# Reordering of the setup phase: context evacuation split over two engines, mask counts moved one key group earlier, value units reordered, and the output-weight split moved into the first pass

A Trainium2 kernel in raw Bass, reviewed for correctness before it was run.

## The reference

~~~python
import numpy as np
import jax
import jax.numpy as jnp
def _softmax(x, axis=-1):
    return jax.nn.softmax(x, axis=axis)
def _gelu(x):
    return jax.nn.gelu(x, approximate=True)
def _silu(x):
    return jax.nn.silu(x)
def _sigmoid(x):
    return jax.nn.sigmoid(x)
def _layernorm(x, axis=-1, eps=1e-05):
    m = jnp.mean(x, axis=axis, keepdims=True)
    v = jnp.var(x, axis=axis, keepdims=True)
    return (x - m) / jnp.sqrt(v + eps)
def _scatter_add(tgt, idx, src, axis=0):
    return tgt.at[idx].add(src)
def _segment_sum(src, seg, n):
    return jax.ops.segment_sum(src, seg, n)
kernel_name = 'mk_xattn_seq_d1_seqx_r2_ce3723'
def setup_inputs(seed: int=0):
    np.random.seed(seed)
    _w = jnp.asarray
    def _rec_inputs():
        import jax
        import jax.numpy as jnp
        _rk = jax.random.key(seed)
        x = -0.000296 + 1 * jax.random.normal(jax.random.fold_in(_rk, 1), (2, 2048, 640), jnp.float32)
        _lenS = 2048 - jax.random.randint(jax.random.fold_in(_rk, 7), (2,), 0, max(1, 2048 // 4) + 1, jnp.int32)
        _lenS2 = 154 - jax.random.randint(jax.random.fold_in(_rk, 8), (2,), 0, max(1, 154 // 4) + 1, jnp.int32)
        _ctx_2048P = jax.random.normal(jax.random.fold_in(_rk, 11), (2, 16, 1024), jnp.float32)
        _ctx_2048c = jax.random.dirichlet(jax.random.fold_in(_rk, 511), 0.3 * jnp.ones((16,), jnp.float32), (2, 154))
        _ctx_2048t = jnp.einsum('bsk,bkd->bsd', _ctx_2048c, _ctx_2048P)
        _ctx_2048t = _ctx_2048t * jax.lax.rsqrt(jnp.mean(jnp.square(_ctx_2048t)) + 1e-12) * 0.953939
        ctx_2048 = 0.00118529 + 0.99962 * (_ctx_2048t + 0.3 * jax.random.normal(jax.random.fold_in(_rk, 611), (2, 154, 1024), jnp.float32))
        fside_Bx4x4_0 = jax.random.uniform(jax.random.fold_in(_rk, 12), (2, 4, 4), jnp.float32, 0.0, 0.981965)
        return (x, ctx_2048, fside_Bx4x4_0)
    x, ctx_2048, fside_Bx4x4_0 = _rec_inputs()
    def _L0_xattn_setup():
        import jax, jax.numpy as jnp
        import numpy as np
        HEADS = 20
        NUM_IP_TOKENS = 4
        NUM_DUMMY_TOKENS = 4
        IP_SCALE = 1.0
        ASPECT_RATIO = 1.0
        NEG = -10000.0
        def _grid_hw(seq_len, aspect_ratio):
            width = int((seq_len / aspect_ratio) ** 0.5)
            height = seq_len // width
            while width * height != seq_len:
                if width * height < seq_len:
                    width += 1
                else:
                    width -= 1
                height = seq_len // width
            return (height, width)
        def _sdpa(q, k, v, mask=None):
            dh = q.shape[-1]
            scores = jnp.einsum('bhqd,bhkd->bhqk', q, k) / jnp.sqrt(jnp.asarray(dh, q.dtype))
            if mask is not None:
                scores = scores + mask
            probs = jax.nn.softmax(scores, axis=-1)
            return jnp.einsum('bhqk,bhkd->bhqd', probs, v)
        def _split_heads(x, heads):
            b, l, d = x.shape
            return x.reshape(b, l, heads, d // heads).transpose(0, 2, 1, 3)
        def _merge_heads(x):
            b, h, l, dh = x.shape
            return x.transpose(0, 2, 1, 3).reshape(b, l, h * dh)
        def _ip_mask(bbox, batch_size, seq_len, dtype):
            M = bbox.shape[1]
            height, width = _grid_hw(seq_len, ASPECT_RATIO)
            x = jnp.linspace(0.0, 1.0, width, dtype=dtype)
            y = jnp.linspace(0.0, 1.0, height, dtype=dtype)
            yg, xg = jnp.meshgrid(y, x, indexing='ij')
            xg = xg.reshape(-1)
            yg = yg.reshape(-1)
            x1, y1, x2, y2 = (bbox[..., 0:1], bbox[..., 1:2], bbox[..., 2:3], bbox[..., 3:4])
            inside = (xg >= x1) & (xg <= x2) & (yg >= y1) & (yg <= y2)
            ip_mask = jnp.where(inside, 0.0, NEG).astype(dtype)
            ip_mask = jnp.transpose(ip_mask, (0, 2, 1))[:, None]
            ip_mask = jnp.repeat(ip_mask, NUM_IP_TOKENS // M, axis=-1)
            dummy = jnp.where(jnp.any(inside, axis=1), NEG, 0.0).astype(dtype)
            dummy = jnp.repeat(dummy[:, None, :, None], NUM_DUMMY_TOKENS, axis=-1)
            return jnp.concatenate([dummy, ip_mask], axis=-1)
        key = jax.random.key(seed)
        ks = jax.random.split(key, 12)
        B, S, D, C = (4, 2048, 640, 1024)
        text_len, M = (77, 4)
        hidden_states = jax.random.normal(ks[0], (B, S, D), jnp.float32)
        encoder_hidden_states = jax.random.normal(ks[1], (B, text_len + NUM_IP_TOKENS + NUM_DUMMY_TOKENS, C), jnp.float32)
        p1 = jax.random.uniform(ks[2], (B, M, 2), jnp.float32)
        p2 = jax.random.uniform(ks[3], (B, M, 2), jnp.float32)
        bbox = jnp.concatenate([jnp.minimum(p1, p2), jnp.maximum(p1, p2)], axis=-1)
        s = 0.02
        w_q = jax.random.normal(ks[4], (D, D), jnp.float32) * s
        w_k = jax.random.normal(ks[5], (C, D), jnp.float32) * s
        w_v = jax.random.normal(ks[6], (C, D), jnp.float32) * s
        w_k_ip = jax.random.normal(ks[7], (C, D), jnp.float32) * s
        w_v_ip = jax.random.normal(ks[8], (C, D), jnp.float32) * s
        w_out = jax.random.normal(ks[9], (D, D), jnp.float32) * s
        b_out = jnp.zeros((D,), jnp.float32)
        return {'hidden_states': hidden_states, 'encoder_hidden_states': encoder_hidden_states, 'bbox': bbox, 'w_q': w_q, 'w_k': w_k, 'w_v': w_v, 'w_k_ip': w_k_ip, 'w_v_ip': w_v_ip, 'w_out': w_out, 'b_out': b_out}
    _L0_xattn_all = _L0_xattn_setup()
    _L0_xattn_in = {k: v for k, v in _L0_xattn_all.items() if k in ('w_q', 'w_k', 'w_v', 'w_k_ip', 'w_v_ip', 'w_out', 'b_out')}
    del _L0_xattn_all
    return {'x': x, 'ctx_2048': ctx_2048, 'fside_Bx4x4_0': fside_Bx4x4_0, 'L0_xattn_w_q': _L0_xattn_in['w_q'], 'L0_xattn_w_k': _L0_xattn_in['w_k'], 'L0_xattn_w_v': _L0_xattn_in['w_v'], 'L0_xattn_w_k_ip': _L0_xattn_in['w_k_ip'], 'L0_xattn_w_v_ip': _L0_xattn_in['w_v_ip'], 'L0_xattn_w_out': _L0_xattn_in['w_out'], 'L0_xattn_b_out': _L0_xattn_in['b_out']}
def reference(x, ctx_2048, fside_Bx4x4_0, L0_xattn_w_q, L0_xattn_w_k, L0_xattn_w_v, L0_xattn_w_k_ip, L0_xattn_w_v_ip, L0_xattn_w_out, L0_xattn_b_out):
    import jax
    import jax.numpy as jnp
    def _L0_xattn_ref(hidden_states, encoder_hidden_states, bbox, w_q, w_k, w_v, w_k_ip, w_v_ip, w_out, b_out):
        import jax, jax.numpy as jnp
        import numpy as np
        HEADS = 20
        NUM_IP_TOKENS = 4
        NUM_DUMMY_TOKENS = 4
        IP_SCALE = 1.0
        ASPECT_RATIO = 1.0
        NEG = -10000.0
        def _grid_hw(seq_len, aspect_ratio):
            width = int((seq_len / aspect_ratio) ** 0.5)
            height = seq_len // width
            while width * height != seq_len:
                if width * height < seq_len:
                    width += 1
                else:
                    width -= 1
                height = seq_len // width
            return (height, width)
        def _sdpa(q, k, v, mask=None):
            dh = q.shape[-1]
            scores = jnp.einsum('bhqd,bhkd->bhqk', q, k) / jnp.sqrt(jnp.asarray(dh, q.dtype))
            if mask is not None:
                scores = scores + mask
            probs = jax.nn.softmax(scores, axis=-1)
            return jnp.einsum('bhqk,bhkd->bhqd', probs, v)
        def _split_heads(x, heads):
            b, l, d = x.shape
            return x.reshape(b, l, heads, d // heads).transpose(0, 2, 1, 3)
        def _merge_heads(x):
            b, h, l, dh = x.shape
            return x.transpose(0, 2, 1, 3).reshape(b, l, h * dh)
        def _ip_mask(bbox, batch_size, seq_len, dtype):
            M = bbox.shape[1]
            height, width = _grid_hw(seq_len, ASPECT_RATIO)
            x = jnp.linspace(0.0, 1.0, width, dtype=dtype)
            y = jnp.linspace(0.0, 1.0, height, dtype=dtype)
            yg, xg = jnp.meshgrid(y, x, indexing='ij')
            xg = xg.reshape(-1)
            yg = yg.reshape(-1)
            x1, y1, x2, y2 = (bbox[..., 0:1], bbox[..., 1:2], bbox[..., 2:3], bbox[..., 3:4])
            inside = (xg >= x1) & (xg <= x2) & (yg >= y1) & (yg <= y2)
            ip_mask = jnp.where(inside, 0.0, NEG).astype(dtype)
            ip_mask = jnp.transpose(ip_mask, (0, 2, 1))[:, None]
            ip_mask = jnp.repeat(ip_mask, NUM_IP_TOKENS // M, axis=-1)
            dummy = jnp.where(jnp.any(inside, axis=1), NEG, 0.0).astype(dtype)
            dummy = jnp.repeat(dummy[:, None, :, None], NUM_DUMMY_TOKENS, axis=-1)
            return jnp.concatenate([dummy, ip_mask], axis=-1)
        B, S, D = hidden_states.shape
        residual = hidden_states
        end_pos = encoder_hidden_states.shape[1] - (NUM_IP_TOKENS + NUM_DUMMY_TOKENS)
        text = encoder_hidden_states[:, :end_pos]
        ip_h = encoder_hidden_states[:, end_pos:]
        q = _split_heads(hidden_states @ w_q, HEADS)
        k = _split_heads(text @ w_k, HEADS)
        v = _split_heads(text @ w_v, HEADS)
        out_text = _sdpa(q, k, v)
        out_text = _merge_heads(out_text)
        mask_ip = _ip_mask(bbox, B, S, hidden_states.dtype)
        k_ip = _split_heads(ip_h @ w_k_ip, HEADS)
        v_ip = _split_heads(ip_h @ w_v_ip, HEADS)
        out_ip = _merge_heads(_sdpa(q, k_ip, v_ip, mask=mask_ip))
        out = out_text + IP_SCALE * out_ip
        out = out @ w_out + b_out
        out = out + residual
        return out
    x = _L0_xattn_ref(x, ctx_2048, fside_Bx4x4_0, L0_xattn_w_q, L0_xattn_w_k, L0_xattn_w_v, L0_xattn_w_k_ip, L0_xattn_w_v_ip, L0_xattn_w_out, L0_xattn_b_out)
    return x
_drawn_inputs = setup_inputs
def setup_inputs(seed=0):
    import zlib
    import numpy as np
    out = dict(_drawn_inputs(seed))
    spreads = {'L0_xattn_b_out': (0.0, 0.1)}
    factors = {'L0_xattn_w_k': 3.015}
    for name, (base, spread) in spreads.items():
        noise = np.random.default_rng([zlib.crc32(name.encode()), seed]).standard_normal(out[name].shape)
        drawn = base * np.exp(spread * noise) if base else spread * noise
        out[name] = jnp.asarray(drawn.astype(out[name].dtype))
    for name, factor in factors.items():
        out[name] = (out[name] * factor).astype(out[name].dtype)
    return out
~~~

## The kernel before

This version passed the check below.

Parts that the change does not touch are left out, as marked.

~~~python
from contextlib import ExitStack
import numpy as np
import concourse.bass as bass
from concourse import mybir
F32 = mybir.dt.float32
F32R = mybir.dt.float32r
BF16 = mybir.dt.bfloat16
ALU = mybir.AluOpType
ACT = mybir.ActivationFunctionType
AX_X = mybir.AxisListType.X
P = 128
BATCHES, SEQ, D = 2, 2048, 640
CTX, CTX_D = 154, 1024
HEADS, DH = 20, 32
IP = 8
DUMMIES = 4
TEXT = CTX - IP
REM = TEXT - P
TAIL = REM + IP
NEG = -10000.0
SCALE = float(np.float32(1.0) / np.sqrt(np.float32(DH)))
KC = D // P
CC = CTX_D // P
GROUPS = HEADS // 4
QB = 256
QT = QB // P
BLOCKS = BATCHES * SEQ // QB
PER_BATCH = BLOCKS // BATCHES
VW = DH + 1
HALF = D // 2
ROW_MASK, ROW_MAX = 96, 104
STACK = 120
GRID_W, GRID_H = 64, 32
SET_A, SET_B = (0, 1, 2), (3, 4)
FRONT, BACK, NEXT = "front", "back", "next"
STEPS = [
# ... lines 37 to 41 left out
    (BACK, "ST", 3, 0), (BACK, "ST", 3, 1), (BACK, "PV", 2, 0), (BACK, "ST", 3, 2), (BACK, "PV", 2, 1),
    (BACK, "ST", 4, 0), (BACK, "ST", 4, 1), (BACK, "PV", 3, 0), (BACK, "ST", 4, 2), (BACK, "PV", 3, 1),
    (NEXT, "X", 0), (BACK, "PV", 4, 0), (BACK, "PV", 4, 1), (FRONT, "S", 0, 0), (NEXT, "X", 1), (FRONT, "S", 0, 1),
    (BACK, "AT", 0), (FRONT, "S", 1, 0), (BACK, "AT", 1), (BACK, "O", 0, 0), (FRONT, "S", 1, 1), (NEXT, "X", 2),
    (BACK, "O", 0, 1), (FRONT, "S", 2, 0), (BACK, "O", 1, 0), (FRONT, "S", 2, 1), (BACK, "O", 1, 1),
]
X_CHUNKS = ((0, 2), (2, 4), (4, 5))
NX = len(X_CHUNKS)
AT_CHUNKS = ((0, 4), (4, 5))
V_UNITS = [(keys, c0, c1) for keys in ("ip", "batch 0", "rest", "batch 1") for c0, c1 in ((0, 512), (512, D))]
V_PLACES = {("X", 0): (0, 1), ("S", 1, 0): (2, 3), ("S", 2, 0): (4, 5), None: (6, 7)}
COUNTS = {1: (0, 3), 2: (3, 6), 3: (6, 8)}
GENERAL = {"X": 1, "AUX": 1, "Q": 1}
SCORES = {"S": 2}
def uses(stage, table):
    return sum(table.get(s[1], 0) for s in STEPS if s[0] == stage)
GEN_F, GEN_B, GEN_N = (uses(stage, GENERAL) for stage in (FRONT, BACK, NEXT))
SC_F, SC_B = uses(FRONT, SCORES), uses(BACK, SCORES)
GEN_ALL = GEN_F + GEN_B + GEN_N
class Iteration:
    def __init__(self, t, stages, front_batch, back_batch):
        self.t, self.stages = t, stages
        self.front, self.back, self.next = (stage in stages for stage in (FRONT, BACK, NEXT))
        self.batch = {FRONT: front_batch, BACK: back_batch, NEXT: None}
        if isinstance(t, int) and t == 0:
            self.gen0, self.sc0 = GEN_N, 0
        else:
            self.gen0, self.sc0 = t * GEN_ALL + (GEN_N - GEN_B), t * (SC_F + SC_B) - SC_B
            if isinstance(t, int) and t == BLOCKS:
                self.gen0 -= GEN_N
        self.parity = (self.gen0 if isinstance(t, int) else GEN_N - GEN_B) % 2
# ... lines 73 to 92 left out
def attention_kernel(nc, x, ctx, boxes, wq, wk, wv, wk_ip, wv_ip, wo, b_out,
# ... lines 94 to 96 left out
    mask_dram = nc.dram_tensor("mask_scratch", (IP, BATCHES * SEQ), F32, kind="Internal").ap()
    with ExitStack() as stack:
        def sb(name, shape, dt=F32, where=stack):
            return where.enter_context(nc.sbuf_tensor(name, shape, dt))
        def sem(name):
            return stack.enter_context(nc.semaphore(name))
# ... lines 103 to 117 left out
        with ExitStack() as setup:
# ... lines 119 to 127 left out
            with ExitStack() as first:
                row_raw = sb("row_raw", [STACK - ROW_MASK, 4 * CTX], where=first)
                row_consts = sb("row_consts", [STACK - ROW_MASK, 4 * CTX], F32R, first)
            v_rest = sb("v_rest", [BATCHES * REM, D], where=setup)
            v_rest_ip = sb("v_rest_ip", [BATCHES * IP, D], where=setup)
        w_v_ip = wo_raw[:, 0:CC, :]
        inside = wo_raw[0:9, CC:2 * KC, :].bitcast(BF16).rearrange("p a b -> p (a b)")[:, 0:SEQ]
        k_hi, k_lo = (k_tail[i][:].rearrange("p h k -> p (h k)")[:, 0:GROUPS * BATCHES * CTX]
                      .rearrange("p (g b k) -> p g b k", g=GROUPS, b=BATCHES) for i in range(2))
        xt_hi, xt_lo = sb("xt_hi", [P, KC, QB], F32R), sb("xt_lo", [P, KC, QB], F32R)
        q_hi, q_lo = sb("q_hi", [P, GROUPS, QB], F32R), sb("q_lo", [P, GROUPS, QB], F32R)
        q_stack = sb("q_stack", [P, HEADS, QB], F32R)
# ... lines 140 to 143 left out
        o_both = sb("o_both", [P, QT, 8, DH])
        attn = sb("attn", [P, QT, D])
        bias = sb("bias", [P, D])
        x_res = sb("x_res", [P, QT, D])
        at_hi, at_lo = sb("at_hi", [P, QT, D], F32R), sb("at_lo", [P, QT, D], F32R)
        out_sb = sb("out_sb", [P, QT, D])
        bank = [stack.enter_context(nc.psum_tensor(f"bank{i}", [P, 512], F32)) for i in range(8)]
        general, scores, scores_t, product = bank[0:2], bank[2:4], bank[4:6], bank[6:8]
        s_ident, s_ctx, s_grid, s_rows = sem("ident_in"), sem("ctx_in"), sem("grid_in"), sem("stack_rows_in")
        s_row_raw, s_row_consts = sem("row_consts_in"), sem("row_consts_ready")
        s_wk = [sem(f"wk_in{g}") for g in range(GROUPS)]
        s_wv, s_wv_ip, s_wq, s_wo = sem("wv_in"), sem("wv_ip_in"), sem("wq_in"), sem("wo_in")
        s_ones, s_bias, s_fill, s_ktail_zero = sem("ones_in"), sem("bias_in"), sem("filled"), sem("k_tail_zero")
        s_ctx_tr, s_ctx_t = sem("ctx_transposed"), sem("ctx_t_ready")
        s_kp, s_khi, s_klo = sem("k_product"), sem("k_hi_ready"), sem("k_lo_ready")
        s_kst = [sem(f"k_stack{b}_in") for b in range(BATCHES)]
        s_vp, s_vc, s_vt, s_ktail = sem("v_product"), sem("v_copied"), sem("v_tail_in"), sem("k_tail_ready")
        s_wsplit_hi, s_wsplit = sem("w_hi_ready"), sem("w_lo_ready")
        s_msk, s_cnt, s_mval = sem("mask_chain"), sem("mask_counts"), sem("mask_values")
        x_loaded, xt_ready, xh_done = sem("x_loaded"), sem("x_transposed"), sem("xt_hi_ready")
        gen_freed = sem("general_bank_freed")
        q_ready, qh_done = sem("q_product"), sem("q_hi_ready")
        stack_in = [sem("stack_a_in"), sem("stack_b_in")]
        s_ready, s_freed = sem("scores_ready"), sem("maxima_taken")
        split_hi, split_done = sem("max_hi_ready"), [sem("max_a_split"), sem("max_b_split")]
        aux_ready, aux_in = sem("maxima_transposed"), [sem("aux_a_in"), sem("aux_b_in")]
        st_ready, exp_done = sem("scores_t_ready"), sem("exp_done")
        pv_ready, recip_done, norm_done, att_done = sem("pv_ready"), sem("recip_done"), sem("normalised"), sem("attn_ready")
        at_ready, ah_done, al_done = sem("attn_transposed"), sem("at_hi_ready"), sem("at_lo_ready")
        o_ready, out_done = sem("out_product"), sem("out_ready")
        stored = sem("dram_stored")
        xr_loaded, xr_ready = sem("x_res_loaded"), sem("x_res_biased")
        STACK_PARTS = ((0, "hi"), (32, "lo"), (64, "hi"))
        K_PARTS = ((0, k_hi), (32, k_hi), (64, k_lo))
        N_STACK_DMAS = 4 * len(STACK_PARTS) + 1
# ... lines 179 to 186 left out
        def _(sp):
            sp.dma_start(ctx_main[:], ctx[:, 0:P, :].rearrange("b p c -> p b c")).then_inc(s_ctx, 16)
            sp.dma_start(ident[:], c_ident).then_inc(s_ident, 16)
            for b in range(BATCHES):
                sp.dma_start(ctx_rest[REM * b:REM * (b + 1), :], ctx[b, P:TEXT, :]).then_inc(s_ctx, 16)
                o = BATCHES * REM + IP * b
                sp.dma_start(ctx_rest[o:o + IP, :], ctx[b, TEXT:CTX, :]).then_inc(s_ctx, 16)
            sp.dma_start(small[0:8, 0:4], boxes.rearrange("b m c -> (b m) c")).then_inc(s_grid, 16)
            sp.dma_start(small[0:8, 8:8 + GRID_W + GRID_H], c_grid).then_inc(s_grid, 16)
# ... lines 196 to 204 left out
            sp.wait_ge(s_row_consts, 1)
            for b in range(BATCHES):
                sp.dma_start(k_stack[b][ROW_MASK:STACK, :, :].bitcast(F32).rearrange("p (g j) k -> p g (j k)", j=4),
                             row_consts[:].bitcast(F32).unsqueeze(1).to_broadcast([STACK - ROW_MASK, GROUPS, 4 * CTX])
                             ).then_inc(s_rows, 16)
                sp.dma_start(v_tail[b][:], c_ones.unsqueeze(1).to_broadcast([P, GROUPS, 8 * VW])).then_inc(s_ones, 16)
            for g in range(GROUPS):
                sp.wait_ge(s_kp, g + 1)
                sp.dma_start(w_kv[:, :, P * g:P * (g + 1)], column_group(wv, g)).then_inc(s_wv, 16)
                if g in (2, 3):
                    b = g - 2
                    sp.wait_ge(s_mval, 4 * (b + 1))
                    sp.dma_start(mask_dram[:, b * SEQ:(b + 1) * SEQ], mask[:]).then_inc(stored, 16)
            def keys_to_stack(b):
                for row, src in K_PARTS:
                    for j in range(4):
                        sp.dma_start(k_stack[b][row:row + DH, j:HEADS:4, :].bitcast(F32),
                                     src[DH * j:DH * (j + 1), :, b, :].bitcast(F32)).then_inc(s_kst[b], 16)
            def rest_of_setup():
                keys_to_stack(1)
                sp.wait_ge(s_vp, 2)
                sp.dma_start(wo_raw[:, KC:2 * KC, :], wo.rearrange("(c p) n -> p c n", p=P)).then_inc(s_wo, 16)
                sp.wait_ge(s_ones, 16 * BATCHES)
                sp.wait_ge(s_vc, 6)
                for b in range(BATCHES):
                    for j in range(4):
                        r = 32 * j
                        sp.dma_start(v_tail[b][r:r + REM, :, VW * j:VW * j + DH],
                                     v_rest[REM * b:REM * (b + 1), :].rearrange("p (g j d) -> p g j d", j=4, d=DH)[:, :, j, :]
                                     ).then_inc(s_vt, 16)
                        sp.dma_start(v_tail[b][r + REM:r + TAIL, :, VW * (4 + j):VW * (4 + j) + DH],
                                     v_rest_ip[IP * b:IP * (b + 1), :].rearrange("p (g j d) -> p g j d", j=4, d=DH)[:, :, j, :]
                                     ).then_inc(s_vt, 16)
                sp.wait_ge(s_vp, len(V_UNITS))
                sp.dma_start(bias[:], b_out.rearrange("(a n) -> a n", a=1).to_broadcast([P, D])).then_inc(s_bias, 16)
            def body(it):
                t = it.t
                for n, groups in enumerate((SET_A, SET_B)):
                    if it.back:
                        sp.wait_ge(gen_freed, it.gen_after("AUX", n))
                        for i, g in enumerate(groups):
                            src = aux_rows[n][16 * i:16 * (i + 1), :].bitcast(F32).unsqueeze(1).to_broadcast([16, 4, QB])
                            sp.dma_start(q_stack[ROW_MAX:STACK, 4 * g:4 * g + 4, :].bitcast(F32), src
                                         ).then_inc(aux_in[n], 16)
                    if n == 0 and it.next:
                        sp.wait_ge(xt_ready, t * NX + NX)
                        sp.dma_start(x_in[:], x_rows[bass.ds(t * QB + QB, QB), :].rearrange("(a p) d -> p a d", p=P)
# ... lines 252 to 259 left out
                for n, groups in enumerate((SET_A, SET_B)):
                    g0, g1 = groups[0], groups[-1] + 1
                    if it.front:
                        sp.wait_ge(gen_freed, it.gen_after("Q", g1 - 1))
                        if it.back:
                            sp.wait_ge(st_ready, 15 * t - 15 + 3 * g1)
                        for row, part in STACK_PARTS:
# ... lines 267 to 271 left out
                        sp.dma_start(q_stack[ROW_MASK:ROW_MAX, 4 * g0:4 * g1, :].bitcast(F32), src
                                     ).then_inc(stack_in[n], 16)
                if not it.back:
                    rest_of_setup()
                if it.back:
                    for qt in range(QT):
                        sp.wait_ge(out_done, t * 4 - 4 + 2 * qt + 2)
                        sp.dma_start(out_rows[bass.ds(t * QB - QB + qt * P, P), :], out_sb[:, qt, :]).then_inc(stored, 16)
            iterations(sp, body)
            sp.wait_ge(stored, 16 * (BATCHES + QT * BLOCKS))
        @block.gpsimd
        def _(pool):
            nc.gpsimd.memset(max_parts[0][:].bitcast(mybir.dt.uint32), 0).then_inc(s_fill, 1)
            for b in range(BATCHES):
                nc.gpsimd.memset(v_main[b][:], 1.0).then_inc(s_fill, 1)
            for b in range(BATCHES):
                pool.wait_ge(s_kst[b], 16 * 12)
            for b in range(BATCHES):
                nc.gpsimd.memset(k_tail[b][:].bitcast(mybir.dt.uint32), 0).then_inc(s_ktail_zero, 1)
            pool.wait_ge(s_bias, 16)
            def body(it):
                t = it.t
                for stage, kind, args, gen, sc in it.steps():
                    if kind == "PV":
                        g, qt = args
                        if (g, qt) == (3, 0):
                            pool.wait_ge(xr_loaded, t * 16)
                            nc.gpsimd.tensor_tensor(x_res[:], x_res[:], bias[:].unsqueeze(1).to_broadcast([P, QT, D]),
                                                    ALU.add).then_inc(xr_ready, 1)
                        pool.wait_ge(norm_done, t * 10 - 10 + 2 * g + qt + 1)
                        nc.gpsimd.tensor_tensor(attn[:, qt, P * g:P * (g + 1)].rearrange("p (h d) -> p h d", d=DH),
                                                o_both[:, qt, 0:4, :], o_both[:, qt, 4:8, :], ALU.add
                                                ).then_inc(att_done, 1)
            iterations(pool, body)
        @block.scalar
        def _(act):
            for g in range(GROUPS):
                act.wait_ge(s_kp, g + 1)
                ps = k_bank(g)
                nc.scalar.activation(k_hi[:, g, :, 0:TEXT],
                                     ps[:, 0:BATCHES * TEXT].rearrange("p (b k) -> p b k", b=BATCHES),
                                     ACT.Copy, scale=SCALE).then_inc(s_khi, 1)
                nc.scalar.activation(k_hi[:, g, :, TEXT:CTX],
                                     ps[:, BATCHES * TEXT:BATCHES * CTX].rearrange("p (b k) -> p b k", b=BATCHES),
                                     ACT.Copy, scale=SCALE).then_inc(s_khi, 1)
                if g == 2:
                    act.wait_ge(s_wq, 16)
                    nc.scalar.activation(wq_hi[:], wq_raw[:], ACT.Copy).then_inc(s_wsplit_hi, 1)
            def copy_values(units):
                for n in units:
                    keys, c0, c1 = V_UNITS[n]
                    act.wait_ge(s_vp, n + 1)
                    src = v_bank(n)[:, 0:c1 - c0]
                    if keys in ("ip", "rest"):
                        dst = v_rest_ip if keys == "ip" else v_rest
                        nc.scalar.activation(dst[:, c0:c1], src[0:dst.shape[0], :], ACT.Copy).then_inc(s_vc, 1)
                    else:
                        b = 0 if keys == "batch 0" else 1
                        nc.scalar.activation(v_main[b][:, c0 // DH:c1 // DH, 0:DH], src.rearrange("p (h d) -> p h d", d=DH),
                                             ACT.Copy).then_inc(s_vc, 1)
            def x_high(u, count, ps):
                c0, c1 = X_CHUNKS[u]
                act.wait_ge(xt_ready, count)
                nc.scalar.activation(xt_hi[:, c0:c1, :].rearrange("p c q -> p (c q)"), ps[:, 0:(c1 - c0) * QB], ACT.Copy
                                     ).then_inc(xh_done, 1)
            for u in range(NX):
                x_high(u, u + 1, general[u % 2])
            def body(it):
                t = it.t
                if not it.back:
                    act.wait_ge(s_fill, 1 + BATCHES)
                    act.wait_ge(stored, 16 * BATCHES)
                    act.wait_ge(s_rows, 16 * BATCHES)
                for stage, kind, args, gen, sc in it.steps():
                    bank_a = general[(it.parity + gen) % 2]
                    if not it.back:
                        copy_values(V_PLACES.get((kind, *args), ()))
                    if kind == "X":
                        if args[0] == 0:
                            act.wait_ge(q_ready, t * GROUPS + GROUPS)
                        x_high(args[0], t * NX + NX + args[0] + 1, bank_a)
                    if kind == "Q":
                        g = args[0]
                        n = 0 if g in SET_A else 1
                        act.wait_ge(q_ready, t * GROUPS + g + 1)
                        if it.back:
                            act.wait_ge(stack_in[n], t * (16 * N_STACK_DMAS))
                        nc.scalar.activation(q_hi[:, g, :], bank_a[:, 0:QB], ACT.Copy).then_inc(qh_done, 1)
                    if kind == "ST":
                        g, u = args
                        act.wait_ge(st_ready, t * 15 - 15 + 3 * g + u + 1)
                        src = scores_t[(3 * g + u) % 2]
                        if u < 2:
                            dst = p_main[:, g % 2, 2 * u:2 * u + 2, :].rearrange("p h q -> p (h q)")
                            nc.scalar.activation(dst, src[:], ACT.Exp).then_inc(exp_done, 1)
                        else:
                            nc.scalar.activation(p_tail[:, g % 2, :], src[:, 0:QB], ACT.Exp).then_inc(exp_done, 1)
                    if kind == "AT":
                        qt = args[0]
                        for u, (c0, c1) in enumerate(AT_CHUNKS):
                            act.wait_ge(at_ready, t * 4 - 4 + 2 * qt + u + 1)
                            nc.scalar.activation(at_hi[:, qt, P * c0:P * c1], scores_t[u][:, 0:P * (c1 - c0)], ACT.Copy).then_inc(ah_done, 1)
                if not it.back:
                    copy_values(V_PLACES[None])
                    act.wait_ge(s_wo, 16)
                    nc.scalar.activation(wo_hi, wo_raw[:, KC:2 * KC, :], ACT.Copy).then_inc(s_wsplit_hi, 1)
            iterations(act, body)
        @block.vector
        def _(dve):
            box, xs, ys = small[0:8, 0:4], small[0:8, 8:8 + GRID_W], small[0:8, 8 + GRID_W:8 + GRID_W + GRID_H]
            gx, gy = small[0:8, 144:144 + GRID_W], small[0:8, 208:208 + GRID_H]
            dve.wait_ge(s_grid, 48)
            nc.vector.tensor_copy(pick[0:9, :], small[0:9, 128:128 + BATCHES * IP])
            nc.vector.memset(inside, 1.0)
            nc.vector.tensor_scalar(gx, xs, box[:, 0:1], None, ALU.is_ge)
            nc.vector.tensor_scalar(gy, ys, box[:, 1:2], None, ALU.is_ge).then_inc(s_msk, 1)
            dve.wait_ge(s_msk, 1)
            nc.vector.scalar_tensor_tensor(out=gx, in0=xs, scalar=box[:, 2:3], in1=gx, op0=ALU.is_le, op1=ALU.mult)
            nc.vector.scalar_tensor_tensor(out=gy, in0=ys, scalar=box[:, 3:4], in1=gy, op0=ALU.is_le, op1=ALU.mult
                                           ).then_inc(s_msk, 1)
            dve.wait_ge(s_msk, 2)
            nc.vector.tensor_tensor(inside[0:8, :].rearrange("p (y x) -> p y x", x=GRID_W),
                                    gy.unsqueeze(2).to_broadcast([8, GRID_H, GRID_W]),
                                    gx.unsqueeze(1).to_broadcast([8, GRID_H, GRID_W]), ALU.mult).then_inc(s_msk, 1)
            dve.wait_ge(s_row_raw, 16)
            nc.vector.tensor_copy(row_consts[:], row_raw[:]).then_inc(s_row_consts, 1)
            for b in range(BATCHES):
                for half in range(2):
                    u = 2 * b + half
                    dve.wait_ge(s_ctx_tr, u + 1)
                    nc.vector.tensor_copy(ctx_t[:, 4 * half:4 * half + 4, b * TEXT:b * TEXT + P],
                                          bank[u][:].rearrange("p (c k) -> p c k", c=4)).then_inc(s_ctx_t, 1)
            dve.wait_ge(s_ctx_tr, 5)
            rest = bank[4][:, 0:CC * BATCHES * TAIL].rearrange("p (c k) -> p c k", c=CC)
            nc.vector.tensor_copy(rest_t[:], rest)
            for b in range(BATCHES):
                nc.vector.tensor_copy(ctx_t[:, :, b * TEXT + P:(b + 1) * TEXT], rest[:, :, b * REM:(b + 1) * REM])
            nc.vector.tensor_copy(ctx_t[:, :, BATCHES * TEXT:], rest[:, :, BATCHES * REM:]).then_inc(s_ctx_t, 1)
            def mask_values(first, end):
                for n in range(first, end):
                    dve.wait_ge(s_cnt, n + 1)
                    if n == 4:
                        dve.wait_ge(stored, 16)
                    c = n % 4
                    nc.vector.tensor_scalar(mask[:, 512 * c:512 * (c + 1)], bank[2 + n % 3][0:IP, :], -1.0, -NEG,
                                            ALU.max, ALU.mult).then_inc(s_mval, 1)
            for g in range(GROUPS):
                ps = k_bank(g)
                dve.wait_ge(s_khi, 2 * g + 2)
                for u, (c0, c1, k0, k1) in enumerate(((0, BATCHES * TEXT, 0, TEXT),
                                                      (BATCHES * TEXT, BATCHES * CTX, TEXT, CTX))):
                    for b in range(BATCHES):
                        w = (c1 - c0) // BATCHES
                        last = nc.vector.scalar_tensor_tensor(
                            out=k_lo[:, g, b, k0:k1], in0=ps[:, c0 + b * w:c0 + (b + 1) * w], scalar=SCALE,
                            in1=k_hi[:, g, b, k0:k1].bitcast(F32), op0=ALU.mult, op1=ALU.subtract)
                    last.then_inc(s_klo, 1)
                if g in COUNTS:
                    mask_values(*COUNTS[g])
                if g == 2:
                    dve.wait_ge(s_wsplit_hi, 1)
                    nc.vector.tensor_tensor(wq_lo[:], wq_raw[:], wq_hi[:].bitcast(F32), ALU.subtract
                                            ).then_inc(s_wsplit, 1)
            def rest_of_setup():
                dve.wait_ge(s_ktail_zero, BATCHES)
                dve.wait_ge(s_rows, 16 * BATCHES)
                for b in range(BATCHES):
                    for j in range(4):
                        nc.vector.tensor_copy(k_tail[b][0:STACK, j:HEADS:4, 32 * j:32 * j + TAIL],
                                              k_stack[b][0:STACK, j:HEADS:4, P:CTX].bitcast(F32)).then_inc(s_ktail, 1)
                dve.wait_ge(s_wsplit_hi, 2)
                nc.vector.tensor_tensor(wo_lo, wo_raw[:, KC:2 * KC, :], wo_hi.bitcast(F32), ALU.subtract).then_inc(s_wsplit, 1)
            def x_low(u, count, ps):
                c0, c1 = X_CHUNKS[u]
                dve.wait_ge(xh_done, count)
                nc.vector.tensor_tensor(xt_lo[:, c0:c1, :].rearrange("p c q -> p (c q)"), ps[:, 0:(c1 - c0) * QB],
                                        xt_hi[:, c0:c1, :].bitcast(F32).rearrange("p c q -> p (c q)"),
                                        ALU.subtract).then_inc(gen_freed, 1)
            for u in range(NX):
                x_low(u, u + 1, general[u % 2])
            def body(it):
                t = it.t
                if not it.back:
                    dve.wait_ge(s_fill, 1 + BATCHES)
                for stage, kind, args, gen, sc in it.steps():
                    bank_a = general[(it.parity + gen) % 2]
                    if kind == "X":
                        x_low(args[0], t * NX + NX + args[0] + 1, bank_a)
                    if kind == "Q":
                        g = args[0]
                        dve.wait_ge(qh_done, t * GROUPS + g + 1)
                        nc.vector.tensor_tensor(q_lo[:, g, :], bank_a[:, 0:QB], q_hi[:, g, :].bitcast(F32),
                                                ALU.subtract).then_inc(gen_freed, 1)
                    if kind == "S":
                        g, qt = args
                        for pair in range(2):
                            dve.wait_ge(s_ready, it.sc0 + sc + pair + 1)
                            src = scores[(sc + pair) % 2][:, 0:2 * CTX].rearrange("p (h k) -> p h k", h=2)
                            dst = neg_max[:, qt, g, 4 * pair:4 * pair + 4].rearrange("p (h s) -> p h s", s=2)
                            nc.vector.tensor_reduce(dst[:, :, 0], src[:, :, 0:TEXT], AX_X, ALU.max, negate=True)
                            nc.vector.tensor_reduce(dst[:, :, 1], src[:, :, TEXT:CTX], AX_X, ALU.max, negate=True
                                                    ).then_inc(s_freed, 1)
                        for n, groups in enumerate((SET_A, SET_B)):
                            if (g, qt) == (groups[-1], QT - 1):
                                c0, c1 = 8 * groups[0], 8 * (groups[-1] + 1)
                                parts = max_parts[n][:, :, 0:2 * (c1 - c0)].rearrange("p a (m e) -> p a m e", e=2)
                                whole = neg_max[:].rearrange("p a g e -> p a (g e)")[:, :, c0:c1]
                                dve.wait_ge(s_freed, it.sc0 + sc + 2)
                                nc.vector.tensor_copy(parts[:, :, :, 0], whole).then_inc(split_hi, 1)
                                dve.wait_ge(split_hi, t * 2 + (1 if n == 0 else 0))
                                nc.vector.tensor_tensor(parts[:, :, :, 1], whole, parts[:, :, :, 0].bitcast(F32),
                                                        ALU.subtract).then_inc(split_done[n], 1)
                    if kind == "AUX":
                        n = args[0]
                        dve.wait_ge(aux_ready, t * 2 - 2 + n + 1)
                        nc.vector.tensor_copy(aux_rows[n][:], bank_a[0:aux_rows[n].shape[0], 0:QB]
                                              ).then_inc(gen_freed, 1)
                    if kind == "PV":
                        g, qt = args
                        n = t * 10 - 10 + 2 * g + qt
                        dve.wait_ge(pv_ready, n + 1)
                        both = product[qt][:, 0:8 * VW].rearrange("p (e d) -> p e d", d=VW)
                        nc.vector.reciprocal(inv_den[:, qt, :], both[:, :, DH]).then_inc(recip_done, 1)
                        dve.wait_ge(recip_done, n + 1)
                        if g > 0:
                            dve.wait_ge(att_done, n - 1)
                        nc.vector.tensor_tensor(o_both[:, qt, :, :], both[:, :, 0:DH],
                                                inv_den[:, qt, :].unsqueeze(2).to_broadcast([P, 8, DH]), ALU.mult
                                                ).then_inc(norm_done, 1)
                    if kind == "AT":
                        qt = args[0]
                        for u, (c0, c1) in enumerate(AT_CHUNKS):
                            dve.wait_ge(ah_done, t * 4 - 4 + 2 * qt + u + 1)
                            nc.vector.tensor_tensor(at_lo[:, qt, P * c0:P * c1], scores_t[u][:, 0:P * (c1 - c0)],
                                                    at_hi[:, qt, P * c0:P * c1].bitcast(F32), ALU.subtract
                                                    ).then_inc(al_done, 1)
                    if kind == "O":
                        qt, half = args
                        if (qt, half) == (0, 0):
                            dve.wait_ge(xr_ready, t + 0)
                        dve.wait_ge(o_ready, t * 4 - 4 + 2 * qt + half + 1)
                        cols = slice(HALF * half, HALF * (half + 1))
                        nc.vector.tensor_tensor(out_sb[:, qt, cols], product[half][:, 0:HALF], x_res[:, qt, cols], ALU.add
                                                ).then_inc(out_done, 1)
                if not it.back:
                    rest_of_setup()
            iterations(dve, body)
        @block.tensor
        def _(pe):
            pe.wait_ge(s_ident, 16)
            pe.wait_ge(s_ctx, 16 * 5)
            for b in range(BATCHES):
                for half in range(2):
                    for c in range(4):
                        last = nc.tensor.transpose(bank[2 * b + half][:, P * c:P * (c + 1)],
                                                   ctx_main[:, b, P * (4 * half + c):P * (4 * half + c + 1)], ident[:])
                    last.then_inc(s_ctx_tr, 1)
            n = BATCHES * TAIL
            for c in range(CC):
                last = nc.tensor.transpose(bank[4][:, n * c:n * (c + 1)], ctx_rest[0:n, P * c:P * (c + 1)], ident[0:n, 0:n])
            last.then_inc(s_ctx_tr, 1)
            pe.wait_ge(s_ctx_t, 5)
            pe.wait_ge(s_msk, 3)
            text, both = BATCHES * TEXT, BATCHES * CTX
            for g in range(GROUPS):
                pe.wait_ge(s_wk[g], 32)
                if g >= 3:
                    pe.wait_ge(s_klo, 2 * (g - 2))
                ps = k_bank(g)
                for c in range(CC):
                    nc.tensor.matmul(ps[:, 0:text], w_kv[:, c, P * g:P * (g + 1)], ctx_t[:, c, 0:text],
                                     start=(c == 0), stop=(c == CC - 1))
                for c in range(CC):
                    last = nc.tensor.matmul(ps[:, text:both], w_k_ip[:, c, P * g:P * (g + 1)], ctx_t[:, c, text:both],
                                            start=(c == 0), stop=(c == CC - 1))
                last.then_inc(s_kp, 1)
                for n in range(*COUNTS.get(g, (0, 0))):
                    b, c = n // 4, n % 4
                    if n >= 3:
                        pe.wait_ge(s_mval, n - 2)
                    nc.tensor.matmul(bank[2 + n % 3][0:IP, :], pick[0:9, IP * b:IP * (b + 1)],
                                     inside[:, 512 * c:512 * (c + 1)], start=True, stop=True).then_inc(s_cnt, 1)
            def make_values(units):
                for n in units:
                    keys, c0, c1 = V_UNITS[n]
                    if n == 0:
                        pe.wait_ge(s_klo, 2 * GROUPS)
# ... lines 559 to 562 left out
                    if n >= 4:
                        pe.wait_ge(s_vc, n - 3)
                    rows = {"ip": rest_t[:, :, BATCHES * REM:], "rest": rest_t[:, :, 0:BATCHES * REM],
                            "batch 0": ctx_t[:, :, 0:P], "batch 1": ctx_t[:, :, TEXT:TEXT + P]}[keys]
                    for c in range(CC):
                        last = nc.tensor.matmul(v_bank(n)[0:rows.shape[2], 0:c1 - c0], rows[:, c, :],
                                                (w_v_ip if keys == "ip" else w_kv)[:, c, c0:c1],
                                                start=(c == 0), stop=(c == CC - 1))
                    last.then_inc(s_vp, 1)
            def transpose_x(u, ps):
# ... lines 573 to 590 left out
            def body(it):
                t = it.t
                if not it.back:
                    pe.wait_ge(s_wsplit, 1)
                for stage, kind, args, gen, sc in it.steps():
                    if not it.back:
# ... lines 597 to 681 left out
                    if kind == "O":
# ... lines 683 to 685 left out
                        if qt > 0:
                            pe.wait_ge(out_done, t * 4 - 4 + 2 * qt + half - 1)
                        cols = slice(HALF * half, HALF * (half + 1))
                        split_product(product[half][:, 0:HALF],
                                      lambda c: at_hi[:, qt, P * c:P * (c + 1)], lambda c: at_lo[:, qt, P * c:P * (c + 1)],
                                      lambda c: wo_hi[:, c, cols], lambda c: wo_lo[:, c, cols]).then_inc(o_ready, 1)
                if not it.back:
                    make_values(V_PLACES[None])
                    pe.wait_ge(s_vc, len(V_UNITS))
                    pe.wait_ge(s_ktail, 4 * BATCHES)
                    pe.wait_ge(s_vt, 16 * 8 * BATCHES)
                    pe.wait_ge(s_wsplit, 2)
            iterations(pe, body)
_INS = ["x", "ctx_2048", "fside_Bx4x4_0", "L0_xattn_w_q", "L0_xattn_w_k", "L0_xattn_w_v",
# ... lines 700 to 722 left out
def kernel(**inputs):
# ... lines 724 to 728 left out
    args = [nc.dram_tensor(name, a.shape, mybir.dt.from_np(a.dtype), kind="ExternalInput").ap()
            for name, a in arrays.items()]
    out = nc.dram_tensor("out_0", (BATCHES, SEQ, D), F32, kind="ExternalOutput").ap()
# ... lines 732 to 735 left out
~~~

## The change

The change shortens the serial setup before the steady loop. ScalarE takes half of the `ctx_main` transposes out of PSUM, GpSimd fills the ones row of the mask operand, and TensorE waits for the mask chain only when it reaches the mask counts, which now start after key group 0. The value units for the tail rows run earlier, so their DMAs start earlier. The hi/lo split of `wo` moves forward into the first pass, at `W_O_PLACE`, instead of trailing it, and the load of `wo` moves ahead of `keys_to_stack(1)`.

~~~diff
--- before.py
+++ after.py
@@ -47,11 +47,12 @@
 ]
 X_CHUNKS = ((0, 2), (2, 4), (4, 5))
 NX = len(X_CHUNKS)
 AT_CHUNKS = ((0, 4), (4, 5))
-V_UNITS = [(keys, c0, c1) for keys in ("ip", "batch 0", "rest", "batch 1") for c0, c1 in ((0, 512), (512, D))]
+V_UNITS = [(keys, c0, c1) for keys in ("ip", "rest", "batch 0", "batch 1") for c0, c1 in ((0, 512), (512, D))]
 V_PLACES = {("X", 0): (0, 1), ("S", 1, 0): (2, 3), ("S", 2, 0): (4, 5), None: (6, 7)}
-COUNTS = {1: (0, 3), 2: (3, 6), 3: (6, 8)}
+W_O_PLACE = ("S", 2, 0)
+COUNTS = {0: (0, 3), 1: (3, 6), 2: (6, 8)}
 GENERAL = {"X": 1, "AUX": 1, "Q": 1}
 SCORES = {"S": 2}
 def uses(stage, table):
     return sum(table.get(s[1], 0) for s in STEPS if s[0] == stage)
@@ -149,13 +150,14 @@
         out_sb = sb("out_sb", [P, QT, D])
         bank = [stack.enter_context(nc.psum_tensor(f"bank{i}", [P, 512], F32)) for i in range(8)]
         general, scores, scores_t, product = bank[0:2], bank[2:4], bank[4:6], bank[6:8]
         s_ident, s_ctx, s_grid, s_rows = sem("ident_in"), sem("ctx_in"), sem("grid_in"), sem("stack_rows_in")
+        s_ones_row = sem("ones_row_filled")
         s_row_raw, s_row_consts = sem("row_consts_in"), sem("row_consts_ready")
         s_wk = [sem(f"wk_in{g}") for g in range(GROUPS)]
         s_wv, s_wv_ip, s_wq, s_wo = sem("wv_in"), sem("wv_ip_in"), sem("wq_in"), sem("wo_in")
         s_ones, s_bias, s_fill, s_ktail_zero = sem("ones_in"), sem("bias_in"), sem("filled"), sem("k_tail_zero")
-        s_ctx_tr, s_ctx_t = sem("ctx_transposed"), sem("ctx_t_ready")
+        s_ctx_tr, s_ctx_t, s_ctx_t_act = sem("ctx_transposed"), sem("ctx_t_ready"), sem("ctx_t_ready_act")
         s_kp, s_khi, s_klo = sem("k_product"), sem("k_hi_ready"), sem("k_lo_ready")
         s_kst = [sem(f"k_stack{b}_in") for b in range(BATCHES)]
         s_vp, s_vc, s_vt, s_ktail = sem("v_product"), sem("v_copied"), sem("v_tail_in"), sem("k_tail_ready")
         s_wsplit_hi, s_wsplit = sem("w_hi_ready"), sem("w_lo_ready")
@@ -210,23 +212,23 @@
                 sp.dma_start(v_tail[b][:], c_ones.unsqueeze(1).to_broadcast([P, GROUPS, 8 * VW])).then_inc(s_ones, 16)
             for g in range(GROUPS):
                 sp.wait_ge(s_kp, g + 1)
                 sp.dma_start(w_kv[:, :, P * g:P * (g + 1)], column_group(wv, g)).then_inc(s_wv, 16)
-                if g in (2, 3):
-                    b = g - 2
+                if g in (1, 2):
+                    b = g - 1
                     sp.wait_ge(s_mval, 4 * (b + 1))
                     sp.dma_start(mask_dram[:, b * SEQ:(b + 1) * SEQ], mask[:]).then_inc(stored, 16)
             def keys_to_stack(b):
                 for row, src in K_PARTS:
                     for j in range(4):
                         sp.dma_start(k_stack[b][row:row + DH, j:HEADS:4, :].bitcast(F32),
                                      src[DH * j:DH * (j + 1), :, b, :].bitcast(F32)).then_inc(s_kst[b], 16)
             def rest_of_setup():
-                keys_to_stack(1)
                 sp.wait_ge(s_vp, 2)
                 sp.dma_start(wo_raw[:, KC:2 * KC, :], wo.rearrange("(c p) n -> p c n", p=P)).then_inc(s_wo, 16)
+                keys_to_stack(1)
                 sp.wait_ge(s_ones, 16 * BATCHES)
-                sp.wait_ge(s_vc, 6)
+                sp.wait_ge(s_vc, 4)
                 for b in range(BATCHES):
                     for j in range(4):
                         r = 32 * j
                         sp.dma_start(v_tail[b][r:r + REM, :, VW * j:VW * j + DH],
@@ -280,8 +282,9 @@
             iterations(sp, body)
             sp.wait_ge(stored, 16 * (BATCHES + QT * BLOCKS))
         @block.gpsimd
         def _(pool):
+            nc.gpsimd.memset(inside, 1.0).then_inc(s_ones_row, 1)
             nc.gpsimd.memset(max_parts[0][:].bitcast(mybir.dt.uint32), 0).then_inc(s_fill, 1)
             for b in range(BATCHES):
                 nc.gpsimd.memset(v_main[b][:], 1.0).then_inc(s_fill, 1)
             for b in range(BATCHES):
@@ -304,8 +307,12 @@
                                                 ).then_inc(att_done, 1)
             iterations(pool, body)
         @block.scalar
         def _(act):
+            for b in range(BATCHES):
+                act.wait_ge(s_ctx_tr, 2 * b + 1)
+                nc.scalar.activation(ctx_t[:, 0:4, b * TEXT:b * TEXT + P],
+                                     bank[2 * b][:].rearrange("p (c k) -> p c k", c=4), ACT.Copy).then_inc(s_ctx_t_act, 1)
             for g in range(GROUPS):
                 act.wait_ge(s_kp, g + 1)
                 ps = k_bank(g)
                 nc.scalar.activation(k_hi[:, g, :, 0:TEXT],
@@ -313,9 +320,9 @@
                                      ACT.Copy, scale=SCALE).then_inc(s_khi, 1)
                 nc.scalar.activation(k_hi[:, g, :, TEXT:CTX],
                                      ps[:, BATCHES * TEXT:BATCHES * CTX].rearrange("p (b k) -> p b k", b=BATCHES),
                                      ACT.Copy, scale=SCALE).then_inc(s_khi, 1)
-                if g == 2:
+                if g == 3:
                     act.wait_ge(s_wq, 16)
                     nc.scalar.activation(wq_hi[:], wq_raw[:], ACT.Copy).then_inc(s_wsplit_hi, 1)
             def copy_values(units):
                 for n in units:
@@ -345,8 +352,11 @@
                 for stage, kind, args, gen, sc in it.steps():
                     bank_a = general[(it.parity + gen) % 2]
                     if not it.back:
                         copy_values(V_PLACES.get((kind, *args), ()))
+                        if (kind, *args) == W_O_PLACE:
+                            act.wait_ge(s_wo, 16)
+                            nc.scalar.activation(wo_hi, wo_raw[:, KC:2 * KC, :], ACT.Copy).then_inc(s_wsplit_hi, 1)
                     if kind == "X":
                         if args[0] == 0:
                             act.wait_ge(q_ready, t * GROUPS + GROUPS)
                         x_high(args[0], t * NX + NX + args[0] + 1, bank_a)
@@ -372,42 +382,38 @@
                             act.wait_ge(at_ready, t * 4 - 4 + 2 * qt + u + 1)
                             nc.scalar.activation(at_hi[:, qt, P * c0:P * c1], scores_t[u][:, 0:P * (c1 - c0)], ACT.Copy).then_inc(ah_done, 1)
                 if not it.back:
                     copy_values(V_PLACES[None])
-                    act.wait_ge(s_wo, 16)
-                    nc.scalar.activation(wo_hi, wo_raw[:, KC:2 * KC, :], ACT.Copy).then_inc(s_wsplit_hi, 1)
             iterations(act, body)
         @block.vector
         def _(dve):
             box, xs, ys = small[0:8, 0:4], small[0:8, 8:8 + GRID_W], small[0:8, 8 + GRID_W:8 + GRID_W + GRID_H]
             gx, gy = small[0:8, 144:144 + GRID_W], small[0:8, 208:208 + GRID_H]
             dve.wait_ge(s_grid, 48)
             nc.vector.tensor_copy(pick[0:9, :], small[0:9, 128:128 + BATCHES * IP])
-            nc.vector.memset(inside, 1.0)
             nc.vector.tensor_scalar(gx, xs, box[:, 0:1], None, ALU.is_ge)
             nc.vector.tensor_scalar(gy, ys, box[:, 1:2], None, ALU.is_ge).then_inc(s_msk, 1)
             dve.wait_ge(s_msk, 1)
             nc.vector.scalar_tensor_tensor(out=gx, in0=xs, scalar=box[:, 2:3], in1=gx, op0=ALU.is_le, op1=ALU.mult)
             nc.vector.scalar_tensor_tensor(out=gy, in0=ys, scalar=box[:, 3:4], in1=gy, op0=ALU.is_le, op1=ALU.mult
                                            ).then_inc(s_msk, 1)
+            for b in range(BATCHES):
+                dve.wait_ge(s_ctx_tr, 2 * b + 2)
+                nc.vector.tensor_copy(ctx_t[:, 4:8, b * TEXT:b * TEXT + P],
+                                      bank[2 * b + 1][:].rearrange("p (c k) -> p c k", c=4)).then_inc(s_ctx_t, 1)
+            dve.wait_ge(s_ctx_tr, 5)
+            rest = bank[4][:, 0:CC * BATCHES * TAIL].rearrange("p (c k) -> p c k", c=CC)
+            nc.vector.tensor_copy(rest_t[:], rest)
+            for b in range(BATCHES):
+                nc.vector.tensor_copy(ctx_t[:, :, b * TEXT + P:(b + 1) * TEXT], rest[:, :, b * REM:(b + 1) * REM])
+            nc.vector.tensor_copy(ctx_t[:, :, BATCHES * TEXT:], rest[:, :, BATCHES * REM:]).then_inc(s_ctx_t, 1)
+            dve.wait_ge(s_ones_row, 1)
             dve.wait_ge(s_msk, 2)
             nc.vector.tensor_tensor(inside[0:8, :].rearrange("p (y x) -> p y x", x=GRID_W),
                                     gy.unsqueeze(2).to_broadcast([8, GRID_H, GRID_W]),
                                     gx.unsqueeze(1).to_broadcast([8, GRID_H, GRID_W]), ALU.mult).then_inc(s_msk, 1)
             dve.wait_ge(s_row_raw, 16)
             nc.vector.tensor_copy(row_consts[:], row_raw[:]).then_inc(s_row_consts, 1)
-            for b in range(BATCHES):
-                for half in range(2):
-                    u = 2 * b + half
-                    dve.wait_ge(s_ctx_tr, u + 1)
-                    nc.vector.tensor_copy(ctx_t[:, 4 * half:4 * half + 4, b * TEXT:b * TEXT + P],
-                                          bank[u][:].rearrange("p (c k) -> p c k", c=4)).then_inc(s_ctx_t, 1)
-            dve.wait_ge(s_ctx_tr, 5)
-            rest = bank[4][:, 0:CC * BATCHES * TAIL].rearrange("p (c k) -> p c k", c=CC)
-            nc.vector.tensor_copy(rest_t[:], rest)
-            for b in range(BATCHES):
-                nc.vector.tensor_copy(ctx_t[:, :, b * TEXT + P:(b + 1) * TEXT], rest[:, :, b * REM:(b + 1) * REM])
-            nc.vector.tensor_copy(ctx_t[:, :, BATCHES * TEXT:], rest[:, :, BATCHES * REM:]).then_inc(s_ctx_t, 1)
             def mask_values(first, end):
                 for n in range(first, end):
                     dve.wait_ge(s_cnt, n + 1)
                     if n == 4:
@@ -427,9 +433,9 @@
                             in1=k_hi[:, g, b, k0:k1].bitcast(F32), op0=ALU.mult, op1=ALU.subtract)
                     last.then_inc(s_klo, 1)
                 if g in COUNTS:
                     mask_values(*COUNTS[g])
-                if g == 2:
+                if g == 3:
                     dve.wait_ge(s_wsplit_hi, 1)
                     nc.vector.tensor_tensor(wq_lo[:], wq_raw[:], wq_hi[:].bitcast(F32), ALU.subtract
                                             ).then_inc(s_wsplit, 1)
             def rest_of_setup():
@@ -438,10 +444,8 @@
                 for b in range(BATCHES):
                     for j in range(4):
                         nc.vector.tensor_copy(k_tail[b][0:STACK, j:HEADS:4, 32 * j:32 * j + TAIL],
                                               k_stack[b][0:STACK, j:HEADS:4, P:CTX].bitcast(F32)).then_inc(s_ktail, 1)
-                dve.wait_ge(s_wsplit_hi, 2)
-                nc.vector.tensor_tensor(wo_lo, wo_raw[:, KC:2 * KC, :], wo_hi.bitcast(F32), ALU.subtract).then_inc(s_wsplit, 1)
             def x_low(u, count, ps):
                 c0, c1 = X_CHUNKS[u]
                 dve.wait_ge(xh_done, count)
                 nc.vector.tensor_tensor(xt_lo[:, c0:c1, :].rearrange("p c q -> p (c q)"), ps[:, 0:(c1 - c0) * QB],
@@ -453,8 +457,12 @@
                 t = it.t
                 if not it.back:
                     dve.wait_ge(s_fill, 1 + BATCHES)
                 for stage, kind, args, gen, sc in it.steps():
+                    if not it.back and (kind, *args) == W_O_PLACE:
+                        dve.wait_ge(s_wsplit_hi, 2)
+                        nc.vector.tensor_tensor(wo_lo, wo_raw[:, KC:2 * KC, :], wo_hi.bitcast(F32), ALU.subtract
+                                                ).then_inc(s_wsplit, 1)
                     bank_a = general[(it.parity + gen) % 2]
                     if kind == "X":
                         x_low(args[0], t * NX + NX + args[0] + 1, bank_a)
                     if kind == "Q":
@@ -529,10 +537,10 @@
             n = BATCHES * TAIL
             for c in range(CC):
                 last = nc.tensor.transpose(bank[4][:, n * c:n * (c + 1)], ctx_rest[0:n, P * c:P * (c + 1)], ident[0:n, 0:n])
             last.then_inc(s_ctx_tr, 1)
-            pe.wait_ge(s_ctx_t, 5)
-            pe.wait_ge(s_msk, 3)
+            pe.wait_ge(s_ctx_t, BATCHES + 1)
+            pe.wait_ge(s_ctx_t_act, BATCHES)
             text, both = BATCHES * TEXT, BATCHES * CTX
             for g in range(GROUPS):
                 pe.wait_ge(s_wk[g], 32)
                 if g >= 3:
@@ -545,8 +553,10 @@
                     last = nc.tensor.matmul(ps[:, text:both], w_k_ip[:, c, P * g:P * (g + 1)], ctx_t[:, c, text:both],
                                             start=(c == 0), stop=(c == CC - 1))
                 last.then_inc(s_kp, 1)
                 for n in range(*COUNTS.get(g, (0, 0))):
+                    if n == 0:
+                        pe.wait_ge(s_msk, 3)
                     b, c = n // 4, n % 4
                     if n >= 3:
                         pe.wait_ge(s_mval, n - 2)
                     nc.tensor.matmul(bank[2 + n % 3][0:IP, :], pick[0:9, IP * b:IP * (b + 1)],
~~~

## The check

The check is the build for the chip, then a run in the instruction-level simulator with its race detector on. The run must end, and the outputs must be finite and agree with the reference within bounds. The ways it can end:

A. it passes
B. a data race: two accesses to the same memory (SBUF, PSUM or DRAM) that nothing orders, a PSUM bank conflict among them
C. a semaphore race: a wait that different increments can meet, or an increment or clear that is not ordered with a wait and can change what the wait sees
D. deadlock or hang: instructions wait on each other for ever, whether the build finds the cycle, the simulator stops, or the run times out
E. NaN or inf turns up in an output or on the way
F. wrong values: finite, but they differ from the reference by more than the check allows
G. a read of memory that was never written or still holds another tile's data, or an access out of bounds
H. the build refuses the kernel: no space, an operand or instruction that the hardware rules do not allow, or a check of the builder such as low-precision accumulation
I. the chip stops the program with an error

## The review, before the run

**Context evacuation.** PE increments `s_ctx_tr` in the order of banks 0 to 4.
- ACT reads bank `2 * b` after `2 * b + 1`. DVE reads bank `2 * b + 1` after `2 * b + 2`, and bank 4 after 5.
- ACT and DVE therefore never share a bank, and PE has finished each bank before it is read.
- ACT writes chunks 0:4 and DVE writes 4:8 of the same columns. The rest and ip columns are disjoint from both.
- DVE increments `s_ctx_t` 2 + 1 = 3 times and PE waits `BATCHES + 1` = 3. ACT gives 2 on `s_ctx_t_act` and PE waits 2.
- Both waits stand before the key loop, so counts into banks 2, 3 and 4 cannot meet an unread transpose.

**`inside`.** The Pool memset increments `s_ones_row`, and DVE waits on it before writing rows 0:8. PE waits `s_msk` 3 at `n == 0`, which `COUNTS[0]` contains. Row 8 is ordered through DVE. `inside` occupies chunks 8:10 of `wo_raw`, while `w_v_ip` occupies 0:8. The `wo` DMA waits `s_vp` 2, which follows every count in PE order.

**Mask counts.**
- Group 0 runs n = 0..2 without a bank wait.
- Group 1 waits `s_mval` 1, 2, 3, all produced by DVE in group 0.
- Group 2 waits 4 and 5.
- DVE at n = 4 waits `stored` 16. SP issues that store in its g = 1 trip after `s_kp` 2 and `s_mval` 4, and neither needs n = 4.
- The second store waits `s_mval` 8, so the increments on `stored` cannot be confused. There is no cycle.

**`wq` split.** ACT and DVE both moved to g == 3. `s_wsplit_hi` 1 and `s_wsplit` 1 keep their meaning.

**Value units.** Units 0 and 1 are ip, and 2 and 3 are rest. `s_vc` 4 therefore covers both sources of the `v_tail` DMAs, and ACT increments in order. Bank reuse (`n - 3`) depends on the index only. `v_rest` is allocated after the row constants are freed and can share their space. ACT waits `s_rows` 32 before any value copy, so the earlier write is safe.

**`wo` split, deadlock.**
- In pass 0 SP reaches `rest_of_setup` after the Q groups and waits for units 0 and 1, which PE makes at X 0.
- It then issues `wo`, then `keys_to_stack(1)`.
- ACT at S 2 0 copies units 4 and 5, then waits `s_wo`. DVE waits `s_wsplit_hi` 2 there.
- PE makes units 4 and 5 before S 2 0, with `s_vc` 1 and 2 already met. Nothing it needs lies behind the DVE wait.
- Pool and the `k_tail` copies only start later, because both stack semaphores must reach 192.
- PE still waits `s_wsplit` 2 at the end of the pass.

**`wo` split, storage.** This place deserves the least trust. `wo_hi` and `wo_lo` are now written while units 6 and 7 still read `w_kv` and `ctx_t`, and their definitions are not shown. `wo_raw` has 10 chunks and `wo` is loaded into 5:10. This fits hi in 0:5 and lo in place. Ten chunks would not fit in the eight of `w_kv`. With that layout the earlier readers are those of `w_v_ip`, finished at `s_vp` 2, and the counts that read `inside`, which come before it in PE order.

**Smaller doubts.** The hidden waits in `make_values` must protect `w_kv` by unit number, since "rest" is now its first reader. No hidden wait may still ask for `s_ctx_t` 5.

**Numerics.** A ScalarE Copy of fp32 is exact, so values do not change. Two more semaphores leave the total below the 256 on the core, of which some are reserved.

Chances: A 85, B 6, C 1, D 3, E 1, F 1, G 1, H 1, I 1.

Forecast: A

## The result

The version passed the check.

## Which parts matter

Each of these was run through the same check:

- the change without its part at lines 376 to 392 (from `act.wait_ge(s_wo, 16)`) of the kernel before: failed with a data race ("RaceCondition: Single-core race (core 0) / WRITE(wo_raw) without proper synchronization with prior op WRITE(wo_raw) which is Pool instruction #5, but this WRITE is only synchronized with Pool instructions through #4. / Prior Instruction I-475 :  PL Memset out=[dt.bfloat16@wo_raw_set+10240:[[12800, 9], [1, 2048]]] mode=Const constant=16256  update:S[ones_row_filled]++1")
- the change without its part at lines 457 to 549 (from `bank_a = general[(it.parity + gen) % 2]`) of the kernel before: deadlocked ("DeadlockException: Deadlock detected! / simulate(): machine quiescent with 29 timeline(s) still parked — deadlock: /   core 0 I-1148: parked on SemWait { wait: SyncWait { sync_type: semaphore, id: 124, ant_name: Some("k_hi_ready"), wait_mode: sem_ge_imm, wait_value: Some(2), wait_reg: None }, receive_overhead_ns: 7 }")

## Why

**Filling `inside`.** Pool now runs `nc.gpsimd.memset(inside, 1.0).then_inc(s_ones_row, 1)`. DVE waits `dve.wait_ge(s_ones_row, 1)` before it writes rows 0:8, and PE reaches row 8 through `s_msk` 3.

The first run with a part left out decides this place. That run keeps the Pool memset, but restores the DVE memset and ACT's trailing `wo` split, and drops the DVE wait and the moved context copies. It failed with a WRITE of `wo_raw` not ordered after the Pool Memset that updates `ones_row_filled`. The quoted text does not name the second writer. The restored DVE memset and the mask product both lack the wait.

**Context counts.** DVE increments `s_ctx_t` twice in its loop and once after the rest copies, which makes 3. PE asks for `BATCHES + 1` = 3 there and 2 on `s_ctx_t_act`. ACT takes banks 0 and 2, DVE takes 1, 3 and 4, and their writes to `ctx_t` do not overlap: chunks 0:4 against 4:8 in the main columns, and all chunks of the rest and ip columns by DVE alone.

The second run shows what an old count does. With it, PE stands at `pe.wait_ge(s_ctx_t, 5)` before the key loop, while the DVE code ahead of its key loop supplies only 3. PE never raises `s_kp`, and ACT needs `s_kp` 1 before it writes `k_hi`. DVE, past its context copies, waits for `s_khi` 2, which agrees with the parked wait on `k_hi_ready` 2 in the message; the message does not name the engine. That run also drops the `wo_lo` split, so PE's later wait for `s_wsplit` 2 would have had no second increment. The earlier stop hides this, and it was not run alone.

**Mask counts one group earlier.** At n = 4 DVE waits for `stored` 16. SP issues that store in its g = 1 trip after `s_kp` 2 and `s_mval` 4, and DVE gives the fourth increment at n = 3, before it waits. Had the SP condition stayed at g = 2, the store would sit behind `s_kp` 3. PE's group 2 key matmuls, which raise `s_kp` 3, do not need n = 4, so by the visible code that would only be later (not run).

**Value order.** "ip" is still units 0 and 1, so `sp.wait_ge(s_vp, 2)` still protects `w_v_ip` (chunks 0:8) from the `wo` load into chunks 5:10. "rest" is now units 2 and 3, so `s_vc` 4 covers both sources of the `v_tail` DMAs. The smaller count with the old order would have let SP read `v_rest` before ACT wrote it (not run).

**The `wo` split.** ACT waits for `s_wo` at S 2 0. SP issues that load after the Q groups and after `s_vp` 2. The printed steps around S 2 0 hold no Q, so every Q lies in the omitted earlier lines, and X 0, where units 0 and 1 are made, is printed before S 2 0. Nothing SP needs for the load lies behind ACT's wait. SP also issues `wo` before `keys_to_stack(1)`, so the load does not queue behind twelve more DMAs.

**Not settled.** The homes of `wo_hi` and `wo_lo` are in omitted lines. The race report's row step of 12800 bf16 elements equals ten chunks of 640 fp32, which agrees with a ten-chunk `wo_raw`. The full run passed with the race detector on, but neither run isolates the split's storage, the value order or the mask schedule.

## On a chip

Half of the main columns of `ctx_t` (chunks 0:4 of the first 128 keys of each batch) now pass through a ScalarE Copy. The Trainium skill's page on ScalarE gives identity a table budget of 1 ULP and does not call Copy exact, while its page on SBUF reports ScalarE Copies of fp32 in PSUM that matched byte for byte in the cases measured. The dtype of `ctx_t` is in omitted lines, so bit equality with the DVE copy on a chip is not shown for this kernel. Whether setup becomes shorter there is also open, since no timing is shown.

## The review in hindsight

The forecast was right. The deciding steps were the counts: "DVE increments `s_ctx_t` 2 + 1 = 3 times and PE waits `BATCHES + 1` = 3", and the order Pool memset, DVE wait, PE wait for `inside`. Both runs with a part left out broke at those two places.

Two steps were thinner than they read. "A ScalarE Copy of fp32 is exact" was stated without support: measured byte-for-byte matches cover only the cases tried, identity has a budget of 1 ULP, and the dtype of `ctx_t` is not shown. The deadlock paragraph said SP reaches `rest_of_setup` after the Q groups, but did not show that ACT has passed every Q before it waits for `s_wo`. The printed part of `STEPS` closes that, because no Q appears from line 42 on.

The place named as least trusted, the storage of `wo_hi` and `wo_lo`, was inferred from chunk counts. The row step in the race report agrees with the ten chunks, but no run tests that place by itself.

## What to carry to other kernels

When work on one semaphore is divided between two engines, recount every wait on the old semaphore: here an old 5 against 3 increments stopped the machine. When a fill moves to another engine, even to the top of its code, later accesses to the same bytes must be ordered after it, and a former fill left in place counts as one of them. A stall can be reported at a wait far from the wrong count, so follow each parked wait back to the engine that should have raised it.
